# A change to a kernel

A Trainium2 kernel in Tile for eight cores. Each change is traced through the code before it is run; then its result is given, and at the end why.

## The inputs

From the reference program:

~~~python
kernel_name = 'mk_metaformer_d1_conv_nchw768_r4_69ce9d'
~~~

The reference program's inputs, by name, type and shape, before any split over the cores:

~~~text
x: bfloat16 [8, 192, 16, 16]
L0_conv_Wq: bfloat16 [192, 192]
L0_conv_Wk: bfloat16 [192, 192]
L0_conv_Wv: bfloat16 [192, 192]
L0_conv_Wb: bfloat16 [192, 12]
L0_conv_Wo: bfloat16 [192, 192]
L0_ffn_router_w: bfloat16 [192, 8]
L0_ffn_w_gate: bfloat16 [8, 192, 192]
L0_ffn_w_up: bfloat16 [8, 192, 192]
L0_ffn_w_down: bfloat16 [8, 192, 192]
L0_ffn_ws_gate: bfloat16 [192, 768]
L0_ffn_ws_up: bfloat16 [192, 768]
L0_ffn_ws_down: bfloat16 [768, 192]
L0_ffn_sg_w: bfloat16 [192, 1]
L0_ffn_sg_b: bfloat16 [1]
~~~

## The kernel

This version passes the check below.

~~~python
import numpy as np
import ml_dtypes
import concourse.tile as tile
from concourse import mybir, bass
A = mybir.AluOpType
AF = mybir.ActivationFunctionType
BF = mybir.dt.bfloat16
F32 = mybir.dt.float32
I32T = mybir.dt.int32
def input_shard_spec():
    return {"x": (("core_a", "core_b", "hbm"), None, None, None)}
def _constants():
    bf = ml_dtypes.bfloat16
    c = np.zeros((128, 816), np.float32)
    p = np.arange(128)
    c[:, 0:128] = np.eye(128)
    c[:, 128:256] = (p[:, None] // 16) == (p[None] // 16)
    q, j = np.meshgrid(p % 32, np.arange(32), indexing="ij")
    same = (q // 16) == (j // 16)
    quad = (q // 4) == (j // 4)
    c[:, 256:288] = -1.0 * (quad & (q < j))
    c[:, 288:320] = -1.0 * (same & ~quad & (q > j))
    c[:, 320:352] = same & (q <= j)
    c[:, 352:384] = (q == j)
    c[:, 384:400] = (p[:, None] % 16) == np.arange(16)[None]
    c[:, 400] = (p % 32) < 16
    c[:, 401] = (p % 32) >= 16
    for g in range(2):
        for r in range(96):
            c[r, 416 + g * 192 + 2 * r + g] = 1.0
    return c.astype(bf)
def kernel(tc, ins, outs):
    nc = tc.nc
    V, S, G, T = nc.vector, nc.scalar, nc.gpsimd, nc.tensor
    out = outs[0]
    const_d = nc.inline_tensor(_constants(), name="ktab")
    from contextlib import ExitStack
    with tc.sbuf_pool(name="w", bufs=1) as wp, tc.sbuf_pool(name="a", bufs=1) as sb, \
            tc.psum_pool(name="ps", bufs=4) as pp, ExitStack() as late:
        pools = {}
        def bank(dt=F32, n=512, tag="b"):
            pool, bufs = {"b": (pp, 2), "f": (pp, 2), "o": (pools.get("c"), 2), "m": (pools.get("c"), 1), "s": (pools.get("c"), 1)}[tag]
            return pool.tile([128, n], dt, name="bk", tag=tag, bufs=bufs)
        def rsqrt(v, shape, name):
            y = sb.tile(shape, F32, name=name + "_y")
            a = sb.tile(shape, F32, name=name + "_a")
            q = sb.tile(shape, F32, name=name + "_q")
            V.tensor_scalar(y[:].bitcast(I32T), v.bitcast(I32T), -0.5, float(0x5F3759DF), A.mult, A.add)
            if shape[1:] == [1]:
                V.scalar_tensor_tensor(a[:], y[:], v, y[:], A.mult, A.mult)
            else:
                V.tensor_tensor(a[:], y[:], y[:], A.mult)
                V.tensor_tensor(a[:], a[:], v, A.mult)
            V.tensor_scalar(q[:], a[:], 0.375, -1.25, A.mult, A.add)
            V.tensor_tensor(q[:], q[:], a[:], A.mult)
            V.scalar_tensor_tensor(y[:], q[:], 1.875, y[:], A.add, A.mult)
            return y
        x = wp.tile([96, 2, 256], BF, name="x")
        nc.sync.dma_start(out=x[:], in_=ins["x"][0:1].rearrange("o (p g) a b -> p (o g) (a b)", g=2))
        onesC = wp.tile([128, 128], BF, name="onesC")
        V.memset(onesC[:], 1.0 / 256.0)
        wc = wp.tile([96, 2, 588], BF, name="wc")
        def chan(ap):
            return ap.rearrange("(p g) d -> p g d", g=2)
        nc.sync.dma_start(out=wc[:, :, 192:384], in_=chan(ins["L0_conv_Wk"][:, :]))
        nc.sync.dma_start(out=wc[:, :, 0:192], in_=chan(ins["L0_conv_Wq"][:, :]))
        dm = wp.tile([128, 2], F32, name="dm")
        V.memset(dm[:], 0.0)
        S.activation(dm[:], dm[:], AF.Silu)
        kt = wp.tile([128, 816], BF, name="kt")
        nc.gpsimd.dma_start(out=kt[:], in_=const_d[:, :])
        nc.sync.dma_start(out=wc[:, :, 384:576], in_=chan(ins["L0_conv_Wv"][:, :]))
        nc.sync.dma_start(out=wc[:, :, 576:588], in_=chan(ins["L0_conv_Wb"][:, :]))
        wo = wp.tile([128, 2, 192], BF, name="wo")
        nc.sync.dma_start(out=wo[:, 0, :], in_=ins["L0_conv_Wo"][0:128, :])
        nc.sync.dma_start(out=wo[0:64, 1, :], in_=ins["L0_conv_Wo"][128:192, :])
        rw = wp.tile([96, 2, 9], BF, name="rw")
        nc.sync.dma_start(out=rw[:, :, 0:8], in_=chan(ins["L0_ffn_router_w"][:, :]))
        nc.sync.dma_start(out=rw[:, :, 8:9], in_=chan(ins["L0_ffn_sg_w"][:, :]))
        sgb = wp.tile([128, 1], BF, name="sgb")
        nc.sync.dma_start(out=sgb[:], in_=ins["L0_ffn_sg_b"][:].unsqueeze(0).broadcast_to([128, 1]))
        wsg = wp.tile([96, 2, 768], BF, name="wsg")
        nc.sync.dma_start(out=wsg[:], in_=chan(ins["L0_ffn_ws_gate"][:, :]))
        wsu = wp.tile([96, 2, 768], BF, name="wsu")
        nc.sync.dma_start(out=wsu[:], in_=chan(ins["L0_ffn_ws_up"][:, :]))
        wsd = wp.tile([128, 6, 192], BF, name="wsd")
        nc.sync.dma_start(out=wsd[:], in_=ins["L0_ffn_ws_down"][:, :].rearrange("(p i) d -> p i d", i=6))
        wg = wp.tile([96, 2, 8, 192], BF, name="wg")
        wu = wp.tile([96, 2, 8, 192], BF, name="wu")
        for e in range(8):
            nc.sync.dma_start(out=wg[:, :, e, :], in_=ins["L0_ffn_w_gate"][e:e + 1].rearrange("o (p g) d -> p (o g) d", g=2))
            nc.sync.dma_start(out=wu[:, :, e, :], in_=ins["L0_ffn_w_up"][e:e + 1].rearrange("o (p g) d -> p (o g) d", g=2))
        wd = wp.tile([128, 12, 192], BF, name="wd")
        nc.sync.dma_start(out=wd[:], in_=ins["L0_ffn_w_down"][:, :, :].rearrange("e h d -> (e h) d").rearrange("(p i) d -> p i d", i=12))
        ident = kt[:, 0:128]
        bd16 = kt[:, 128:256]
        mNT = kt[:, 256:288]
        mOff = kt[:, 288:320]
        mP = kt[:, 320:352]
        i16 = kt[:, 384:400]
        def isel(g):
            return kt[0:96, 416 + 192 * g:608 + 192 * g]
        NdX = sb.tile([128, 24, 128], BF, name="NdX")
        MtX = sb.tile([128, 24, 128], BF, name="MtX")
        KP = sb.tile([128, 24, 256], BF, name="KP")
        WU = sb.tile([128, 24, 2, 32], BF, name="WU")
        zz = wp.tile([128, 512], BF, name="zz")
        kn = sb.tile([128, 2, 256], BF, name="kn")
        bk = sb.tile([128, 2, 256], BF, name="bk")
        qn = sb.tile([128, 2, 256], BF, name="qn")
        V.memset(NdX[:], 0.0)
        for t_ in (kn, bk, qn):
            G.memset(t_[:, :, 192:256], 0.0)
        G.memset(zz[:], 0.0)
        G.memset(KP[:, :, 128:256], 0.0)
        G.memset(MtX[:], 0.0)
        G.memset(WU[:], 0.0)
        meo = wp.tile([128, 2], F32, name="meo")
        sbh = sb.tile([128, 1], F32, name="sbh")
        G.tensor_copy(meo[:], kt[:, 400:402])
        G.tensor_scalar(sbh[:], sgb[:], 0.5, None, A.mult)
        pm = bank()
        for g in range(2):
            T.matmul(pm[0:96, 0:256], onesC[0:96, 0:96], x[:, g, :], start=(g == 0), stop=(g == 1))
        xc = sb.tile([96, 2, 256], BF, name="xc")
        sq = sb.tile([96, 2, 256], BF, name="sq")
        pv = bank(tag="f")
        var = sb.tile([128, 2], F32, name="var")
        rh = sb.tile([128, 2], F32, name="rh")
        for hf in range(2):
            t = slice(128 * hf, 128 * hf + 128)
            V.scalar_tensor_tensor(xc[:, :, t], pm[0:96, t].unsqueeze(1).broadcast_to([96, 2, 128]), -256.0 / 192.0, x[:, :, t], A.mult, A.add)
            S.activation(sq[:, :, t], xc[:, :, t], AF.Square)
        for hf in range(2):
            for g in range(2):
                T.matmul(pv[:, hf:hf + 1], sq[:, g, 128 * hf:128 * hf + 128], onesC[0:96, 0:1], start=(g == 0), stop=(g == 1))
        rs_ = []
        for hf in range(2):
            one = slice(hf, hf + 1)
            V.tensor_scalar(var[:, one], pv[:, one], 256.0 / 192.0, 1e-6, A.mult, A.add)
            rs_.append(rsqrt(var[:, one], [128, 1], f"ln1{hf}"))
            V.tensor_scalar(rh[:, one], rs_[hf][:], 0.5, None, A.mult)
        qk = sb.tile([128, 2, 384], BF, name="qk")
        vs = sb.tile([128, 2, 192], BF, name="vs")
        be = sb.tile([128, 2, 12], F32, name="be")
        tt = sb.tile([128, 2, 192], F32, name="tt")
        sqk = sb.tile([128, 2, 384], BF, name="sqk")
        ssq = sb.tile([128, 2, 24], F32, name="ssq")
        R = sb.tile([128, 24, 64], BF, name="R")
        kT = sb.tile([128, 2, 256], BF, name="kT")
        bT = sb.tile([128, 2, 256], BF, name="bT")
        qT = sb.tile([128, 2, 256], BF, name="qT")
        KE = sb.tile([128, 2, 2, 256], BF, name="KE")
        BQ = sb.tile([128, 2, 4, 256], BF, name="BQ")
        def hd(ap):
            return ap.rearrange("p (h d) -> p h d", d=16)
        def bc(ap, n):
            return ap.unsqueeze(2).broadcast_to([128, n, 16])
        b8 = bd16.rearrange("p (c d) -> p c d", c=8)
        def blow(eng, dst, src, n):
            eng.tensor_tensor(dst.rearrange("p u (c d) -> p u c d", c=8), src.unsqueeze(2).broadcast_to([128, n, 8, 16]),
                              b8.unsqueeze(1).broadcast_to([128, n, 8, 16]), A.mult)
        for hf in range(2):
            t = slice(128 * hf, 128 * hf + 128)
            p1, p2 = bank(), bank(tag="f")
            for g in range(2):
                T.matmul(p1[:, 0:384], xc[:, g, t], wc[:, g, 0:384], start=(g == 0), stop=(g == 1))
            for g in range(2):
                T.matmul(p2[:, 0:204], xc[:, g, t], wc[:, g, 384:588], start=(g == 0), stop=(g == 1))
            for g in range(2):
                T.matmul(p2[:, 204:396], xc[:, g, t], isel(g), start=(g == 0), stop=(g == 1))
            S.activation(qk[:, hf, :], p1[:, 0:384], AF.Silu, scale=rs_[hf][:, 0:1])
            S.activation(be[:, hf, :], p2[:, 192:204], AF.Tanh, scale=rh[:, hf:hf + 1])
            S.activation(vs[:, hf, :], p2[:, 0:192], AF.Silu, scale=rs_[hf][:, 0:1])
            S.activation(tt[:, hf, :], p2[:, 204:396], AF.Copy, scale=rs_[hf][:, 0:1])
        def norm(hf):
            V.tensor_tensor(sqk[:, hf, :], qk[:, hf, :], qk[:, hf, :], A.mult)
            V.tensor_reduce(ssq[:, hf, :], hd(sqk[:, hf, :]), mybir.AxisListType.X, A.add)
            V.tensor_scalar(ssq[:, hf, :], ssq[:, hf, :], 1e-6, None, A.add)
            V.tensor_scalar(be[:, hf, :], be[:, hf, :], 0.5, 0.5, A.mult, A.add)
            rn = rsqrt(ssq[:, hf, :], [128, 24], f"l2{hf}")
            u = slice(12 * hf, 12 * hf + 12)
            V.tensor_tensor(hd(kn[:, hf, 0:192]), hd(qk[:, hf, 192:384]), bc(rn[:, 12:24], 12), A.mult)
            V.tensor_tensor(hd(bk[:, hf, 0:192]), hd(kn[:, hf, 0:192]), bc(be[:, hf, :], 12), A.mult)
            V.tensor_tensor(hd(qn[:, hf, 0:192]), hd(qk[:, hf, 0:192]), bc(rn[:, 0:12], 12), A.mult)
            G.tensor_tensor(R[:, u, 48:64], hd(vs[:, hf, :]), bc(be[:, hf, :], 12), A.mult)
            G.tensor_copy(R[:, u, 32:48], hd(bk[:, hf, 0:192]))
            blow(G, KP[:, u, 0:128], hd(kn[:, hf, 0:192]), 12)
        Nc = sb.tile([128, 24, 32], BF, name="Nc")
        Pc = sb.tile([128, 24, 32], BF, name="Pc")
        Mc = sb.tile([128, 24, 32], BF, name="Mc")
        Mt = sb.tile([128, 24, 32], BF, name="Mt")
        Z = [sb.tile([128, 24, 64], BF, name=f"Z{i}") for i in range(3)]
        Y = [sb.tile([128, 24, 32], BF, name=f"Y{i}") for i in range(2)]
        def spread(dst, src, u, engs):
            for r in range(4):
                s = slice(32 * r, 32 * r + 32)
                e = engs[r]
                (e.copy if e is S else e.tensor_copy)(dst[s, u, 32 * r:32 * r + 32], src[s, u, :])
        def flip(src):
            z = bank(BF, 1024, tag="f")
            for ab in range(2):
                T.transpose(z[:, 128 * ab:128 * ab + 128], src[:, 128 * ab:128 * ab + 128], ident)
            return z[:, 0:256]
        def flips(hf):
            z = flip(kn[:, hf])
            S.copy(kT[:, hf], z)
            z2 = flip(bk[:, hf])
            V.tensor_copy(bT[:, hf], z2)
            for e in range(2):
                V.tensor_scalar(BQ[:, hf, e, :], bT[:, hf], meo[:, e:e + 1], None, A.mult)
                S.activation(KE[:, hf, e, :], z, AF.Copy, scale=meo[:, e:e + 1])
            z3 = flip(qn[:, hf])
            S.copy(qT[:, hf], z3)
            for e in range(2):
                V.tensor_scalar(BQ[:, hf, 2 + e, :], qT[:, hf], meo[:, e:e + 1], None, A.mult)
        def gram(hf, pool):
            q = pool.tile([128, 4, 512], F32, name="gq", tag="q")
            for w in range(2):
                lt, rt = (kT, BQ) if w == 0 else (bT, KE)
                n = 4 if w == 0 else 2
                for ab in range(2):
                    for r in range(4):
                        t = slice(128 * ab + 32 * r, 128 * ab + 32 * r + 32)
                        for p in range(4 - 2 * ab):
                            s = slice(32 * p, 32 * p + 32)
                            c0 = 192 * ab + 128 * w
                            T.matmul(q[32 * r:32 * r + 32, p, c0:c0 + 32 * n].rearrange("p (e t) -> p e t", e=n), lt[s, hf, t], rt[s, hf, :, t], start=True, stop=True)
            parts = [(0, 4, 0, 8), (1, 2, 8, 12)]
            def evac(dst, c0, m):
                for ab, np_, u0, u1 in parts:
                    V.tensor_tensor(dst[:, 12 * hf + u0:12 * hf + u1].rearrange("p (a h) w -> p a h w", h=2),
                                    q[:, 0:np_, 192 * ab + c0:192 * ab + c0 + 64].rearrange("p a (h w) -> p a h w", h=2),
                                    m.unsqueeze(1).unsqueeze(1).broadcast_to([128, np_, 2, 32]), A.mult)
            u = slice(12 * hf, 12 * hf + 12)
            evac(Nc, 0, mNT)
            spread(NdX, Nc, u, (V, S, V, S))
            evac(R[:, :, 0:32], 128, mOff)
            evac(Pc, 64, mP)
            spread(KP[:, :, 128:256], Pc, u, (G, G, G, G))
        def solve(hf):
            cur = R
            for it in range(3):
                for p in range(2):
                    u0 = 12 * hf + 6 * p
                    b = bank()
                    bv = b[:, 0:384].rearrange("p (u w) -> p u w", u=6)
                    T.matmul(bv, ident, R[:, u0:u0 + 6, :], start=True, stop=False, skip_group_check=True)
                    for u in range(6):
                        T.matmul(b[:, 64 * u:64 * u + 64], NdX[:, u0 + u, :], cur[:, u0 + u, :], start=False, stop=(u == 5), skip_group_check=True)
                    cp = V.tensor_copy if p else S.copy
                    if it < 2:
                        cp(Z[it][:, u0:u0 + 6, :], bv)
                    else:
                        cp(Mc[:, u0:u0 + 6, :], bv[:, :, 0:32])
                        cp(Z[2][:, u0:u0 + 6, 32:64], bv[:, :, 32:64])
                cur = Z[it]
            Yd = Z[2]
            u = slice(12 * hf, 12 * hf + 12)
            V.transpose(Mt[:, u, :].rearrange("p u w -> p (u w)"), Mc[:, u, :].rearrange("p u w -> p (u w)"))
            spread(MtX, Mt, u, (V, S, V, V))
            for it in range(3):
                for p in range(2):
                    u0 = 12 * hf + 6 * p
                    b = bank()
                    bv = b[:, 0:192].rearrange("p (u w) -> p u w", u=6)
                    T.matmul(bv, ident, Yd[:, u0:u0 + 6, 32:64], start=True, stop=False, skip_group_check=True)
                    for u in range(6):
                        rr = Yd[:, u0 + u, 32:64] if it == 0 else Y[it - 1][:, u0 + u, :]
                        T.matmul(b[:, 32 * u:32 * u + 32], MtX[:, u0 + u, :], rr, start=False, stop=(u == 5), skip_group_check=True)
                    cp = V.tensor_copy if p else S.copy
                    if it < 2:
                        cp(Y[it][:, u0:u0 + 6, :], bv)
                    else:
                        w4 = b[:, 0:192].rearrange("p (q h w d) -> p q h w d", q=3, h=2, w=2)
                        for h in range(2):
                            d = WU[:, u0:u0 + 6].rearrange("p (q h) w e -> p q h w e", h=2)[:, :, h, :, 16 * h:16 * h + 16]
                            cp(d, w4[:, :, h])
        Ac = sb.tile([128, 2, 8, 2, 16], BF, name="Ac")
        AX = sb.tile([128, 2, 8, 2, 128], BF, name="AX")
        Qw = sb.tile([128, 2, 2, 128], BF, name="Qw")
        Qt = sb.tile([128, 2, 2, 128], BF, name="Qt")
        BT = sb.tile([128, 2, 8, 2, 32], BF, name="BT")
        BB = sb.tile([128, 2, 8, 2, 32], BF, name="BB")
        def trans(hf):
            aq, bo = bank(tag="m"), bank(tag="o")
            for w, dst in ((1, bo), (0, aq)):
                T.matmul(dst[:], ident, zz[:], start=True, stop=False, skip_group_check=True)
                for ab in range(2):
                    for p in range(4 - 2 * ab):
                        for h in range(2):
                            u = 12 * hf + 8 * ab + 2 * p + h
                            T.matmul(dst[32 * p:32 * p + 32, 256 * ab:256 * ab + 256], WU[:, u, w, :], KP[:, u, :],
                                     start=False, stop=(h == 1), skip_group_check=True)
            def q8(b):
                return b[:].rearrange("p (a w c d) -> p c a w d", a=2, w=2, c=8)[:, :, :, 0, :]
            for h in range(2):
                S.activation(BT[:, hf, :, :, 16 * h:16 * h + 16], q8(bo), AF.Copy, scale=meo[:, h:h + 1])
            V.transpose(BB[:, hf].rearrange("p c a w -> p (c a w)"), BT[:, hf].rearrange("p c a w -> p (c a w)"))
            V.tensor_tensor(Ac[:, hf], i16.unsqueeze(1).unsqueeze(1).broadcast_to([128, 8, 2, 16]), q8(aq), A.subtract)
            for c0, c1 in ((0, 3), (3, 8)):
                blow(V, AX[:, hf, c0:c1].rearrange("p c a w -> p (c a) w"), Ac[:, hf, c0:c1].rearrange("p c a w -> p (c a) w"), 2 * (c1 - c0))
            S.mul(Qw[:, hf], aq[:].rearrange("p (a w t) -> p a w t", a=2, w=2)[:, :, 1, :], -1.0)
            G.tensor_tensor(Qt[:, hf], Qw[:, hf], qT[:, hf].rearrange("p (a t) -> p a t", a=2), A.add)
            return bo
        ST = [None, BB[:, 0, 0]]
        def outputs(c, bo):
            hf, k = c // 8, c % 8
            for ab in range(2):
                for p in range(4 - 2 * ab):
                    s = slice(32 * p, 32 * p + 32)
                    t = slice(16 * k, 16 * k + 16)
                    T.matmul(bo[s, 256 * ab + 128 + 16 * k:256 * ab + 144 + 16 * k], ST[c][s, ab, :], Qt[s, hf, ab, t], start=False, stop=True, skip_group_check=True)
        def step(c):
            hf, k = c // 8, c % 8
            b = bank(tag="s")
            for ab in range(2):
                T.matmul(b[:, 32 * ab:32 * ab + 32], AX[:, hf, k, ab, :], ST[c][:, ab, :], start=True, stop=True)
            nx = sb.tile([128, 2, 32], BF, name=f"S{c + 1}")
            V.tensor_tensor(nx[:], b[:, 0:64].rearrange("p (a w) -> p a w", a=2), BB[:, hf, k], A.add)
            ST.append(nx[:])
        oT = sb.tile([128, 2, 2, 128], BF, name="oT")
        x1 = sb.tile([128, 2, 192], F32, name="x1")
        x1b = sb.tile([128, 2, 192], BF, name="x1b")
        tn = sb.tile([128, 2, 192], BF, name="tn")
        st = sb.tile([128, 2, 6], F32, name="st")
        mv = sb.tile([128, 2, 2], F32, name="mv")
        v2 = sb.tile([128, 2], F32, name="v2")
        t2 = sb.tile([96, 2, 2, 128], BF, name="t2")
        m8 = sb.tile([128, 2, 8], F32, name="m8")
        ng = sb.tile([128, 2], F32, name="ng")
        th = sb.tile([128, 2, 8], F32, name="th")
        ta = sb.tile([128, 2], F32, name="ta")
        mk = sb.tile([128, 2, 8], F32, name="mk")
        ga = sb.tile([128, 2, 8, 16], BF, name="ga")
        al = sb.tile([128, 2], BF, name="al")
        gm = sb.tile([128, 2, 2, 128], BF, name="gm")
        def post(hf, bo):
            t = slice(128 * hf, 128 * hf + 128)
            one = slice(hf, hf + 1)
            S.copy(oT[:, hf], bo[:].rearrange("p (a w t) -> p a w t", a=2, w=2)[:, :, 1, :])
            b1 = bank(tag="f")
            y = b1[:, 0:192]
            for g in range(2):
                T.matmul(y, x[:, g, t], isel(g), start=(g == 0), stop=False)
            T.matmul(y, oT[:, hf, 0, :], wo[:, 0, :], start=False, stop=False)
            T.matmul(y, oT[0:64, hf, 1, :], wo[0:64, 1, :], start=False, stop=True)
            V.tensor_tensor(x1[:, hf, :], y, tt[:, hf, :], A.add)
            V.bn_stats(st[:, hf, :], x1[:, hf, :])
            V.bn_aggr(mv[:, hf, :], st[:, hf, :])
            V.tensor_scalar(v2[:, one], mv[:, hf, 1:2], 1e-5, None, A.add)
            r2 = rsqrt(v2[:, one], [128, 1], f"ln2{hf}")
            V.tensor_scalar(tn[:, hf, :], x1[:, hf, :], mv[:, hf, 0:1], r2[:, 0:1], A.subtract, A.mult)
            bt = bank(BF, 1024, tag="f")
            for g in range(2):
                T.transpose(bt[0:96, 128 * g:128 * g + 128], tn[:, hf, g::2], ident)
            V.tensor_copy(t2[:, hf], bt[0:96, 0:256].rearrange("p (g t) -> p g t", g=2))
            S.copy(x1b[:, hf, :], x1[:, hf, :])
            bl = bank(tag="f")
            for g in range(2):
                T.matmul(bl[:, 0:9], t2[:, hf, g, :], rw[:, g, :], start=(g == 0), stop=(g == 1))
            V.max(m8[:, hf, :], bl[:, 0:8])
            S.activation(ta[:, one], bl[:, 8:9], AF.Tanh, bias=sbh[:, 0:1], scale=0.5)
            V.tensor_scalar(ng[:, one], m8[:, hf, 0:1], m8[:, hf, 1:2], -0.5, A.add, A.mult)
            S.activation(th[:, hf, :], bl[:, 0:8], AF.Tanh, bias=ng[:, one])
            V.tensor_scalar(al[:, one], ta[:, one], 0.5, 0.5, A.mult, A.add)
            V.tensor_scalar(ta[:, one], ta[:, one], -0.25, 0.25, A.mult, A.add)
            V.tensor_scalar(mk[:, hf, :], bl[:, 0:8], m8[:, hf, 1:2], ta[:, one], A.is_ge, A.mult)
            V.scalar_tensor_tensor(ga[:, hf], th[:, hf, :].unsqueeze(2).broadcast_to([128, 8, 16]), 1.0,
                                   mk[:, hf, :].unsqueeze(2).broadcast_to([128, 8, 16]), A.add, A.mult)
            bg = bank(tag="f")
            T.matmul(bg[:, 0:128], ga[:, hf].rearrange("p e q -> p (e q)"), ident, start=True, stop=True)
            T.matmul(bg[:, 128:256], al[:, one].broadcast_to([128, 128]), ident, start=True, stop=True)
            V.tensor_copy(gm[:, hf], bg[:, 0:256].rearrange("p (a t) -> p a t", a=2))
        wgf = wg[:].rearrange("p g e h -> p g (e h)")
        wuf = wu[:].rearrange("p g e h -> p g (e h)")
        jobs = [("s", i) for i in range(0, 6, 2)] + [("r", i) for i in range(0, 12, 2)]
        fin = sb.tile([96, 2, 2, 128], BF, name="fin")
        every = sb.tile([96, 2, 8, 256], BF, name="every")
        def ffn(hf):
            po = bank(tag="o")
            T.matmul(po[0:96, 0:256], ident[:, 0:96], zz[:, 0:256], start=True, stop=False, skip_group_check=True)
            for g in range(2):
                T.matmul(po[0:96, 128 * g:128 * g + 128], x1b[:, hf, g::2], ident, start=False, stop=False, skip_group_check=True)
            hs = []
            def up(n):
                kind, i0 = jobs[n]
                b = bank(tag="bbm"[n % 3] if hf == 0 else "bfbfms"[n % 6])
                step_ = 6 if kind == "s" else 12
                for j, w_ in enumerate((wsg[:], wsu[:]) if kind == "s" else (wgf, wuf)):
                    for k in range(2):
                        for g in range(2):
                            T.matmul(b[:, 256 * j + 128 * k:256 * j + 128 * k + 128], w_[:, g, i0 + k::step_], t2[:, hf, g, :], start=(g == 0), stop=(g == 1))
                bv = b[:].rearrange("p (j a t) -> p j a t", j=2, a=2)
                s_ = sb.tile([128, 2, 128], BF, name=f"sg{hf}_{n}")
                h_ = sb.tile([128, 2, 128], BF, name=f"h{hf}_{n}")
                S.activation(s_[:], bv[:, 0], AF.Silu)
                V.tensor_tensor(s_[:], bv[:, 1], s_[:], A.mult)
                V.tensor_tensor(h_[:], s_[:], gm[:, hf, 1 if kind == "s" else 0, :].unsqueeze(1).broadcast_to([128, 2, 128]), A.mult)
                hs.append(h_)
            def down(n):
                kind, i0 = jobs[n]
                w_ = wsd if kind == "s" else wd
                for k in range(2):
                    for g in range(2):
                        T.matmul(po[0:96, 128 * g:128 * g + 128], w_[:, i0 + k, g::2], hs[n][:, k, :], start=False,
                                 stop=(n == len(jobs) - 1 and k == 1), skip_group_check=True)
            for n in range(len(jobs) + 2):
                if n < len(jobs):
                    up(n)
                if n >= 2:
                    down(n - 2)
            S.copy(fin[:, hf], po[0:96, 0:256].rearrange("p (g t) -> p g t", g=2))
            with tc.collective(replica_groups=[list(range(8))], shared_outs=[every[:, hf]], sems=1) as cc:
                (recv,) = cc.sems
                cc.remote_dma_broadcast_einops(every[:, hf], fin[:, hf].rearrange("p g t -> p (g t)"), remote_sem=recv, repeat="R p f -> S p R f")
                cc.wait_inc(recv, 16, acquire=[every[:, hf]])
            for g in range(2):
                (nc.sync, nc.scalar)[g].dma_start(out=out[:, :, :, :].rearrange("r (p g) a b -> p r g (a b)", g=2)[:, :, g, 128 * hf:128 * hf + 128],
                              in_=every[:, hf, :, 128 * g:128 * g + 128])
        with tc.psum_pool(name="pq", bufs=1) as pq:
            norm(0)
            flips(0)
            gram(0, pq)
            norm(1)
            flips(1)
            solve(0)
            gram(1, pq)
        pools["c"] = late.enter_context(tc.psum_pool(name="pc", bufs=1))
        bo0 = trans(0)
        for c in range(1, 8):
            step(c)
            outputs(c, bo0)
        solve(1)
        bo1 = trans(1)
        post(0, bo0)
        for c in range(8, 16):
            if c < 15:
                step(c)
            outputs(c, bo1)
        post(1, bo1)
        ffn(0)
        ffn(1)
~~~

## The check

Each version is built for the chip and then run in the instruction-level simulator with its race detector on. The run must end, and the outputs must be finite and agree with the reference within bounds. A version can fail by a data race, a semaphore race, a deadlock, NaN or inf, wrong values, a read of memory that it has not written, or a refusal by the build. The simulator fills memory that was never written with NaN and refuses most reads of bytes that still belong to an earlier tile. Tile gives a tile its slot at its first write; tiles of one tag take their slots in the order in which the code first writes them, while other ready work may be reordered; a deadlock over slots is found when the kernel is built.

## Change 1, to the kernel above

~~~diff
--- before.py
+++ after.py
@@ -38,6 +38,8 @@
     with tc.sbuf_pool(name="w", bufs=1) as wp, tc.sbuf_pool(name="a", bufs=1) as sb, \
             tc.psum_pool(name="ps", bufs=4) as pp, ExitStack() as late:
         pools = {}
+        early = ExitStack()
+        pq = early.enter_context(tc.psum_pool(name="pq", bufs=1))
         def bank(dt=F32, n=512, tag="b"):
             pool, bufs = {"b": (pp, 2), "f": (pp, 2), "o": (pools.get("c"), 2), "m": (pools.get("c"), 1), "s": (pools.get("c"), 1)}[tag]
             return pool.tile([128, n], dt, name="bk", tag=tag, bufs=bufs)
@@ -119,12 +121,18 @@
         sbh = sb.tile([128, 1], F32, name="sbh")
         G.tensor_copy(meo[:], kt[:, 400:402])
         G.tensor_scalar(sbh[:], sgb[:], 0.5, None, A.mult)
+        scr = pq.tile([128, 4, 512], F32, name="gq", tag="q")
+        def busy(rhs, count, n=256):
+            k = rhs.shape[0]
+            for i in range(count):
+                T.matmul(scr[:, i % 4, 0:n], onesC[0:k, :], rhs, start=True, stop=True)
+        busy(onesC[:], 18, 128)
         pm = bank()
         for g in range(2):
             T.matmul(pm[0:96, 0:256], onesC[0:96, 0:96], x[:, g, :], start=(g == 0), stop=(g == 1))
         xc = sb.tile([96, 2, 256], BF, name="xc")
         sq = sb.tile([96, 2, 256], BF, name="sq")
-        pv = bank(tag="f")
+        pv = [bank(), bank()]
         var = sb.tile([128, 2], F32, name="var")
         rh = sb.tile([128, 2], F32, name="rh")
         for hf in range(2):
@@ -133,11 +141,11 @@
             S.activation(sq[:, :, t], xc[:, :, t], AF.Square)
         for hf in range(2):
             for g in range(2):
-                T.matmul(pv[:, hf:hf + 1], sq[:, g, 128 * hf:128 * hf + 128], onesC[0:96, 0:1], start=(g == 0), stop=(g == 1))
+                T.matmul(pv[hf][:, 0:1], sq[:, g, 128 * hf:128 * hf + 128], onesC[0:96, 0:1], start=(g == 0), stop=(g == 1))
         rs_ = []
         for hf in range(2):
             one = slice(hf, hf + 1)
-            V.tensor_scalar(var[:, one], pv[:, one], 256.0 / 192.0, 1e-6, A.mult, A.add)
+            V.tensor_scalar(var[:, one], pv[hf][:, 0:1], 256.0 / 192.0, 1e-6, A.mult, A.add)
             rs_.append(rsqrt(var[:, one], [128, 1], f"ln1{hf}"))
             V.tensor_scalar(rh[:, one], rs_[hf][:], 0.5, None, A.mult)
         qk = sb.tile([128, 2, 384], BF, name="qk")
@@ -173,8 +181,12 @@
             S.activation(be[:, hf, :], p2[:, 192:204], AF.Tanh, scale=rh[:, hf:hf + 1])
             S.activation(vs[:, hf, :], p2[:, 0:192], AF.Silu, scale=rs_[hf][:, 0:1])
             S.activation(tt[:, hf, :], p2[:, 204:396], AF.Copy, scale=rs_[hf][:, 0:1])
+        busy(xc[:, 0, :], 6)
+        for hf in range(2):
+            busy(qk[:, hf, 0:256], 5)
         def norm(hf):
             V.tensor_tensor(sqk[:, hf, :], qk[:, hf, :], qk[:, hf, :], A.mult)
+            busy(sqk[:, hf, 0:256], 5 if hf == 0 else 0)
             V.tensor_reduce(ssq[:, hf, :], hd(sqk[:, hf, :]), mybir.AxisListType.X, A.add)
             V.tensor_scalar(ssq[:, hf, :], ssq[:, hf, :], 1e-6, None, A.add)
             V.tensor_scalar(be[:, hf, :], be[:, hf, :], 0.5, 0.5, A.mult, A.add)
@@ -188,6 +200,7 @@
             blow(G, KP[:, u, 0:128], hd(kn[:, hf, 0:192]), 12)
         Nc = sb.tile([128, 24, 32], BF, name="Nc")
         Pc = sb.tile([128, 24, 32], BF, name="Pc")
+        Pr = sb.tile([128, 24, 32], BF, name="Pr")
         Mc = sb.tile([128, 24, 32], BF, name="Mc")
         Mt = sb.tile([128, 24, 32], BF, name="Mt")
         Z = [sb.tile([128, 24, 64], BF, name=f"Z{i}") for i in range(3)]
@@ -236,14 +249,18 @@
             evac(Nc, 0, mNT)
             spread(NdX, Nc, u, (V, S, V, S))
             evac(R[:, :, 0:32], 128, mOff)
-            evac(Pc, 64, mP)
+            for ab, np_, u0, u1 in parts:
+                S.copy(Pr[:, 12 * hf + u0:12 * hf + u1].rearrange("p (a h) w -> p a h w", h=2),
+                       q[:, 0:np_, 192 * ab + 64:192 * ab + 128].rearrange("p a (h w) -> p a h w", h=2))
+            G.tensor_tensor(Pc[:, u, :], Pr[:, u, :], mP.unsqueeze(1).broadcast_to([128, 12, 32]), A.mult)
             spread(KP[:, :, 128:256], Pc, u, (G, G, G, G))
         def solve(hf):
+            tg = "bf"[hf]
             cur = R
             for it in range(3):
                 for p in range(2):
                     u0 = 12 * hf + 6 * p
-                    b = bank()
+                    b = bank(tag=tg)
                     bv = b[:, 0:384].rearrange("p (u w) -> p u w", u=6)
                     T.matmul(bv, ident, R[:, u0:u0 + 6, :], start=True, stop=False, skip_group_check=True)
                     for u in range(6):
@@ -262,7 +279,7 @@
             for it in range(3):
                 for p in range(2):
                     u0 = 12 * hf + 6 * p
-                    b = bank()
+                    b = bank(tag=tg)
                     bv = b[:, 0:192].rearrange("p (u w) -> p u w", u=6)
                     T.matmul(bv, ident, Yd[:, u0:u0 + 6, 32:64], start=True, stop=False, skip_group_check=True)
                     for u in range(6):
@@ -298,8 +315,8 @@
                 S.activation(BT[:, hf, :, :, 16 * h:16 * h + 16], q8(bo), AF.Copy, scale=meo[:, h:h + 1])
             V.transpose(BB[:, hf].rearrange("p c a w -> p (c a w)"), BT[:, hf].rearrange("p c a w -> p (c a w)"))
             V.tensor_tensor(Ac[:, hf], i16.unsqueeze(1).unsqueeze(1).broadcast_to([128, 8, 2, 16]), q8(aq), A.subtract)
-            for c0, c1 in ((0, 3), (3, 8)):
-                blow(V, AX[:, hf, c0:c1].rearrange("p c a w -> p (c a) w"), Ac[:, hf, c0:c1].rearrange("p c a w -> p (c a) w"), 2 * (c1 - c0))
+            for e, c0, c1 in ((V, 0, 3), (G, 6, 8), (V, 3, 6)):
+                blow(e, AX[:, hf, c0:c1].rearrange("p c a w -> p (c a) w"), Ac[:, hf, c0:c1].rearrange("p c a w -> p (c a) w"), 2 * (c1 - c0))
             S.mul(Qw[:, hf], aq[:].rearrange("p (a w t) -> p a w t", a=2, w=2)[:, :, 1, :], -1.0)
             G.tensor_tensor(Qt[:, hf], Qw[:, hf], qT[:, hf].rearrange("p (a t) -> p a t", a=2), A.add)
             return bo
@@ -339,7 +356,7 @@
             t = slice(128 * hf, 128 * hf + 128)
             one = slice(hf, hf + 1)
             S.copy(oT[:, hf], bo[:].rearrange("p (a w t) -> p a w t", a=2, w=2)[:, :, 1, :])
-            b1 = bank(tag="f")
+            b1 = bank(tag="b")
             y = b1[:, 0:192]
             for g in range(2):
                 T.matmul(y, x[:, g, t], isel(g), start=(g == 0), stop=False)
@@ -351,12 +368,12 @@
             V.tensor_scalar(v2[:, one], mv[:, hf, 1:2], 1e-5, None, A.add)
             r2 = rsqrt(v2[:, one], [128, 1], f"ln2{hf}")
             V.tensor_scalar(tn[:, hf, :], x1[:, hf, :], mv[:, hf, 0:1], r2[:, 0:1], A.subtract, A.mult)
-            bt = bank(BF, 1024, tag="f")
+            bt = bank(BF, 1024, tag="b")
             for g in range(2):
                 T.transpose(bt[0:96, 128 * g:128 * g + 128], tn[:, hf, g::2], ident)
             V.tensor_copy(t2[:, hf], bt[0:96, 0:256].rearrange("p (g t) -> p g t", g=2))
             S.copy(x1b[:, hf, :], x1[:, hf, :])
-            bl = bank(tag="f")
+            bl = bank(tag="b")
             for g in range(2):
                 T.matmul(bl[:, 0:9], t2[:, hf, g, :], rw[:, g, :], start=(g == 0), stop=(g == 1))
             V.max(m8[:, hf, :], bl[:, 0:8])
@@ -368,7 +385,7 @@
             V.tensor_scalar(mk[:, hf, :], bl[:, 0:8], m8[:, hf, 1:2], ta[:, one], A.is_ge, A.mult)
             V.scalar_tensor_tensor(ga[:, hf], th[:, hf, :].unsqueeze(2).broadcast_to([128, 8, 16]), 1.0,
                                    mk[:, hf, :].unsqueeze(2).broadcast_to([128, 8, 16]), A.add, A.mult)
-            bg = bank(tag="f")
+            bg = bank(tag="b")
             T.matmul(bg[:, 0:128], ga[:, hf].rearrange("p e q -> p (e q)"), ident, start=True, stop=True)
             T.matmul(bg[:, 128:256], al[:, one].broadcast_to([128, 128]), ident, start=True, stop=True)
             V.tensor_copy(gm[:, hf], bg[:, 0:256].rearrange("p (a t) -> p a t", a=2))
@@ -376,7 +393,7 @@
         wuf = wu[:].rearrange("p g e h -> p g (e h)")
         jobs = [("s", i) for i in range(0, 6, 2)] + [("r", i) for i in range(0, 12, 2)]
         fin = sb.tile([96, 2, 2, 128], BF, name="fin")
-        every = sb.tile([96, 2, 8, 256], BF, name="every")
+        every = sb.tile([96, 2, 2, 8, 128], BF, name="every")
         def ffn(hf):
             po = bank(tag="o")
             T.matmul(po[0:96, 0:256], ident[:, 0:96], zz[:, 0:256], start=True, stop=False, skip_group_check=True)
@@ -385,7 +402,7 @@
             hs = []
             def up(n):
                 kind, i0 = jobs[n]
-                b = bank(tag="bbm"[n % 3] if hf == 0 else "bfbfms"[n % 6])
+                b = bank(tag="ffm"[n % 3] if hf == 0 else "fmbfsb"[n % 6])
                 step_ = 6 if kind == "s" else 12
                 for j, w_ in enumerate((wsg[:], wsu[:]) if kind == "s" else (wgf, wuf)):
                     for k in range(2):
@@ -396,7 +413,7 @@
                 h_ = sb.tile([128, 2, 128], BF, name=f"h{hf}_{n}")
                 S.activation(s_[:], bv[:, 0], AF.Silu)
                 V.tensor_tensor(s_[:], bv[:, 1], s_[:], A.mult)
-                V.tensor_tensor(h_[:], s_[:], gm[:, hf, 1 if kind == "s" else 0, :].unsqueeze(1).broadcast_to([128, 2, 128]), A.mult)
+                (V if hf else G).tensor_tensor(h_[:], s_[:], gm[:, hf, 1 if kind == "s" else 0, :].unsqueeze(1).broadcast_to([128, 2, 128]), A.mult)
                 hs.append(h_)
             def down(n):
                 kind, i0 = jobs[n]
@@ -410,28 +427,29 @@
                     up(n)
                 if n >= 2:
                     down(n - 2)
-            S.copy(fin[:, hf], po[0:96, 0:256].rearrange("p (g t) -> p g t", g=2))
-            with tc.collective(replica_groups=[list(range(8))], shared_outs=[every[:, hf]], sems=1) as cc:
-                (recv,) = cc.sems
-                cc.remote_dma_broadcast_einops(every[:, hf], fin[:, hf].rearrange("p g t -> p (g t)"), remote_sem=recv, repeat="R p f -> S p R f")
-                cc.wait_inc(recv, 16, acquire=[every[:, hf]])
-            for g in range(2):
+            for g in range(2):
+                (V.tensor_copy if g else S.copy)(fin[:, hf, g], po[0:96, 128 * g:128 * g + 128])
+            for g in range(2):
+                with tc.collective(replica_groups=[list(range(8))], shared_outs=[every[:, hf, g]], sems=1) as cc:
+                    (recv,) = cc.sems
+                    cc.remote_dma_broadcast_einops(every[:, hf, g], fin[:, hf, g], remote_sem=recv, repeat="R p f -> S p R f")
+                    cc.wait_inc(recv, 16, acquire=[every[:, hf, g]])
                 (nc.sync, nc.scalar)[g].dma_start(out=out[:, :, :, :].rearrange("r (p g) a b -> p r g (a b)", g=2)[:, :, g, 128 * hf:128 * hf + 128],
-                              in_=every[:, hf, :, 128 * g:128 * g + 128])
-        with tc.psum_pool(name="pq", bufs=1) as pq:
-            norm(0)
-            flips(0)
-            gram(0, pq)
-            norm(1)
-            flips(1)
-            solve(0)
-            gram(1, pq)
+                                                  in_=every[:, hf, g])
+        norm(0)
+        flips(0)
+        gram(0, pq)
+        norm(1)
+        flips(1)
+        solve(0)
+        gram(1, pq)
+        solve(1)
+        early.close()
         pools["c"] = late.enter_context(tc.psum_pool(name="pc", bufs=1))
         bo0 = trans(0)
         for c in range(1, 8):
             step(c)
             outputs(c, bo0)
-        solve(1)
         bo1 = trans(1)
         post(0, bo0)
         for c in range(8, 16):
~~~

### Trace

1. Hunks in the diff's order:
 - `early`/`pq`: the four-bank pool opens at the top of the kernel.
 - `scr` and `busy`: a tile of tag "q", plus 18 matmuls on `onesC`.
 - `pv` becomes two tiles of tag "b"; its matmuls and the `var` reads follow.
 - `busy` also runs on `xc`, `qk` and, in `norm(0)`, `sqk`.
 - `Pr` is a new SBUF tile; ScalarE evacuates P and GpSimd masks it.
 - `solve` takes tag "b" or "f".
 - `blow` gives 6..8 to GpSimd.
 - `post` banks move from "f" to "b".
 - `every` becomes [96,2,2,8,128].
 - `up` tags change, and `h_` goes on GpSimd for hf 0.
 - `fin` is copied by two engines; there is one collective per g.
 - `solve(1)` moves ahead of `early.close()` and the `pc` pool.

2. PSUM space. Pool `pp` holds b×2 and f×2, which is 4 banks. Tag "q" is [128,4,512] fp32 = 8192 bytes, so 4 banks with bufs=1. That makes 8 of 8. After `early.close()`, `pc` holds o×2, m×1 and s×1, again 4 banks. At no point are `pq` and `pc` both open. Pools nest as w, a, ps, pq; `pq` closes before `pc` opens, so the order is last-in first-out. `ExitStack` is imported above the new line.

3. Does `scr` block `gram(0)` with a single slot? The users of `scr` are `busy(onesC[:], 18, 128)`, `busy(xc...)`, two on `qk`, and the one in `norm`. `norm(0)` issues 5. `norm(1)` comes after `gram(0)` has claimed the slot, where `5 if hf == 0 else 0` gives `range(0)` and no access. The last `scr` write therefore precedes the first write of gram's `q` in code order, and none of those busy matmuls depends on gram. No cycle.

4. Operands of `busy`. Call one: k=128, `onesC[0:128, :]` by `onesC` [128,128], into `scr[:, i % 4, 0:128]`. Call two: k=96, `onesC[0:96, :]` by `xc[:, 0, :]` [96,256], output 256 columns. `qk[:, hf, 0:256]` and `sqk[:, hf, 0:256]` are [128,256]. Every output fits one bank. Writers: `onesC` by the VectorE memset, `xc` by both `hf` trips, `qk` by the Silu, `sqk` by the line just above. Nothing reads `scr`, so its values cannot reach an output.

5. Could a late `scr` write collide with gram's 32-row matmuls in the same bank? The Trainium skill's PSUM page warns of TensorE writes from different row tiles into one bank. Busy uses three or four row groups, beginning at row 0; gram uses rows 32p into bank p. Gram needs `kT`, which needs the `kn` transposes, which need `kn` computed by VectorE from `ssq` and hence `sqk`. The TensorE page says matmuls start and complete in program order, and gram's slot comes only once `scr` is released, so the busy matmuls come first in the queue. The full-array `flip` transposes and VectorE/ScalarE copies also sit between. No overlap shows.

6. `pv`. Tag "b" order is `pm` slot 0, `pv[0]` slot 1, `pv[1]` slot 0 once `pm` is freed. `pm` is read by the two `xc` instructions only, both before any `pv` matmul in code and independent of `pv`. Then `p1` (hf 0) takes `pv[0]`'s slot after `var[:, 0:1]`, and `p1` (hf 1) takes the other after `var[:, 1:2]`. `pv[hf][:, 0:1]` is written by two matmuls with start then stop. The old shared bank had two groups; now each has its own.

7. `Pr`. For ab=0: `Pr[:, 12hf+0:12hf+8]` is a=4,h=2,w=32, and the source is `q[:, 0:4, 64:128]`. For ab=1: `8:12` is a=2, and the source is `q[:, 0:2, 256:320]`. Gram w=0 writes 128 columns from 192ab, so 64..127 and 256..319 hold e=2,3, the P blocks, for exactly p<4 and p<2. All 12 u entries are written before `G.tensor_tensor(Pc[:, u, :], Pr[:, u, :], ...)`, whose operands are all SBUF, so GpSimd is legal. The mask is 0 or 1, so rounding to bf16 first changes nothing. ScalarE and VectorE both read `q`'s banks; Tile serializes a same-bank pair of engines within a tensor.

8. `solve(1)` early. It reads `R`, `NdX` for u 12..23 from `gram(1)`, and writes `Z`, `Y`, `Mc`, `Mt`, `MtX`, `WU` at u 12..23. `trans(0)` reads `WU` at 0..11. Tag "f" after `flips(1)`: each solve bank is filled, copied and dropped within one trip, so two slots rotate. The opening `ident` matmul with start=True remains.

9. `blow`: 0..3, 6..8, 3..6 cover 0..7 without overlap. For GpSimd n=4, `AX` viewed [128,4,128] and `Ac` [128,4,16]; both SBUF, both bf16. `step(6)` and `step(7)` read what GpSimd wrote, through a tracked tile.

10. Bank tags from `post` on. `post` uses "b": b1 slot 0, bt slot 1, bl slot 0, bg slot 1. bt is emptied into `t2` before bl's matmul can run, b1 by `x1`. bl ends at `mk`, without needing bg. `ffn(0)` runs f,f,m,f,f,m,f,f,m; `ffn(1)` runs f,m,b,f,s,b,f,m,b. At "m" the order is aq0, aq1, then n=2. Each up bank ends at its `s_` multiply, which needs no later bank. "o" goes bo0, bo1, po0, po1; bo0's last reader is `post(0)`'s `oT` copy, bo1's is `post(1)`'s. All precede the `ffn` calls. No slot cycle.

11. `h_` for hf 0 on GpSimd: `s_` and `gm` are SBUF bf16; the PSUM read stays in the VectorE line above. For hf 1 it remains VectorE, so GpSimd's collective work does not hold `ffn(1)`'s arithmetic.

12. Output. `fin[:, hf, g]` is [96,128] from `po[0:96, 128g:128g+128]`; both engines read one bank and Tile orders them. The collective's destination `every[:, hf, g]` is [96,8,128] = p,R,f and the source is [96,128] = p,f, so `"R p f -> S p R f"` still matches. The out DMA view is [96,8,128] for channel 2p+g, matching the `g::2` weight columns. `every` keeps 4096 elements.

13. Does `wait_inc(recv, 16, ...)` still count right? The source keeps 96 partitions and eight cores; only the row shrinks from 512 to 256 bytes. Whether the helper's increments depend on row size is not in the printed lines; the passing constant 16 goes with eight senders, and neither that count nor the partitions changed. Each collective requests its own `sems=1`, and each wait acquires exactly the region its DMA then reads. How four such semaphores are assigned is not shown.

14. Weighing. Slots, banks, shapes and writers all close. The riskiest new access is `scr` sharing tag "q" with gram's tile, closed by `5 if hf == 0 else 0`. What stays open is only the unseen collective helper, now used four times rather than twice, where a semaphore race would be the likeliest trouble. The forecast is that the version passes.

Verdict before the run: it passes the check (chance of passing: 86 in 100).

### Result

The version passed the check.

## Why change 1 passed

A near version read memory that it had not written, or went out of bounds:

~~~text
concourse.bass_interp.WorkerFailure: Worker process crashed during simulation: 1 (exit code 1), 2 (exit code 1), 3 (exit code 1), 4 (exit code 1), 5 (exit code 1), 6 (exit code 1), 7 (exit code 1), 8 (exit code 1)
Worker 1 raised RuntimeError: Attempt to read data for sbuf tensor sqk_234 (id: 44) accessed memory that's uninitialized
(The other workers' errors are in this exception's `raised`, and on stderr.)
~~~

From that version to this one:

~~~diff
--- before.py
+++ after.py
@@ -185,8 +185,7 @@
         for hf in range(2):
             busy(qk[:, hf, 0:256], 5)
-        busy(sqk[:, 0, 0:256], 5)
-        busy(sqk[:, 1, 0:256], 5)
         def norm(hf):
             V.tensor_tensor(sqk[:, hf, :], qk[:, hf, :], qk[:, hf, :], A.mult)
+            busy(sqk[:, hf, 0:256], 5 if hf == 0 else 0)
             V.tensor_reduce(ssq[:, hf, :], hd(sqk[:, hf, :]), mybir.AxisListType.X, A.add)
             V.tensor_scalar(ssq[:, hf, :], ssq[:, hf, :], 1e-6, None, A.add)
~~~

The easiest place to break was the warm-up on `sqk`. Its only writer is `V.tensor_tensor(sqk[:, hf, :], qk[:, hf, :], qk[:, hf, :], A.mult)` inside `norm`, and `norm` is first called after the last definition, that of `ffn`. In this version `busy(sqk[:, hf, 0:256], 5 if hf == 0 else 0)` stands directly below that line, so its five reads for `hf` 0 depend on a write already traced.

The near version had `busy(sqk[:, 0, 0:256], 5)` and `busy(sqk[:, 1, 0:256], 5)` before `def norm`. No earlier write existed for Tile to order them after. The message names this: "Attempt to read data for sbuf tensor sqk_234 (id: 44) accessed memory that's uninitialized". The lines that differ are exactly those two calls, removed, and the one call added inside `norm`.

The deciding rule, from the code and the message: a read is made to depend on a write only if that write was traced before it, so a read traced ahead of the tile's first write meets bytes that the tile has not written, and the simulator refuses it for a plain matmul operand such as `sqk`.

The zero count for `hf` 1 also matters. `norm(1)` follows `gram(0, pq)`, whose `q` takes the single slot of tag "q"; with no trips, `scr` is not touched after that. A nonzero count there was not run.

On a chip. No chip run of this version is shown, and a pass in the simulator leaves that open.

The trace in hindsight. The forecast was right. Step 4 decided it, by finding the writer of each `busy` operand: "`sqk` by the line just above". Step 3 closed the second danger, the zero trips for `hf` 1. 

Step 13 left the helper's increments open, since the printed lines do not give them. The count holds: here the `repeat=` push adds 2 per sender to each receiver, and eight senders give 16 whatever the row size. The wait itself holds later accesses of `every[:, hf, g]`, which is what the output DMA reads. How four semaphores are assigned was also unseen; the simulator reported no race over them.

To carry over. When warm-up matmuls that read real tiles are added or moved, find for each operand the instruction that writes it and check that it is issued earlier in the order in which Python runs the code, counting a nested function's body at its call, not at its definition.
